# A change to a kernel

A Trainium2 kernel in raw Bass. Each change is traced through the code before it is run; then its result is given, and at the end why.

## The inputs

From the reference program:

~~~python
kernel_name = 'mk_gps_d1_gnn_r8_30fe5f'
~~~

The reference program's inputs, by name, type and shape:

~~~text
x: float32 [12500, 256]
src: int32 [212500]
dst: int32 [212500]
edge_weight: float32 [212500]
L0_gnn_weight_l: float32 [256, 256]
L0_gnn_bias_l: float32 [256]
L0_gnn_weight_r: float32 [256, 256]
L0_gnn_bias_r: float32 [256]
L0_mix_Wqkv: float32 [256, 768]
L0_mix_Wproj: float32 [256, 256]
L0_mix_bproj: float32 [256]
L0_mix_ln_g: float32 [256]
L0_mix_ln_b: float32 [256]
L0_mix_Wg1: float32 [256, 64]
L0_mix_bg1: float32 [64]
L0_mix_Wg2: float32 [64, 256]
L0_mix_bg2: float32 [256]
L0_ffn_gamma: float32 [256]
L0_ffn_beta: float32 [256]
L0_ffn_Wr: float32 [256, 8]
L0_ffn_br: float32 [8]
L0_ffn_W1: float32 [8, 256, 512]
L0_ffn_b1: float32 [8, 512]
L0_ffn_W2: float32 [8, 512, 256]
L0_ffn_b2: float32 [8, 256]
~~~

## The kernel

This version passes the check below. Parts that the changes do not touch are left out, as marked.

~~~python
from contextlib import ExitStack
import numpy as np
import concourse.bass as bass
from concourse import mybir
F32 = mybir.dt.float32
BF16 = mybir.dt.bfloat16
I32 = mybir.dt.int32
U32 = mybir.dt.uint32
ALU = mybir.AluOpType
ACT = mybir.ActivationFunctionType
AX_X = mybir.AxisListType.X
P = 128
N, D = 12500, 256
E = 212500
NH, HD = 8, 32
GH = 64
NE, HID = 8, 512
EPS = 1e-5
TILES = -(-N // P)
LAST = N - (TILES - 1) * P
PAIRS = TILES // 2
NPAD = TILES * P
HALF = D // P
HC = HID // P
CHUNK_GROUP = 16
WINDOW = 8
BATCH = 4
SPAN = P // 2
# ... lines 29 to 32 left out
BFULL = E // (BATCH * P)
ETILES = CHUNKS // P
EFULL = E // P
NACC = 4
TRASH = NPAD
AGG_ROWS = NPAD + P
assert NPAD <= P * P
assert TILES % 2 == 0 and CHUNKS % P == 0 and CHUNK_GROUP % NACC == 0
CAP = 2 * P
BLOCKS = -(-NPAD // CAP) + NE - 1
# ... lines 43 to 48 stand in the diff
    with ExitStack() as ctx:
        def sb(name, shape, dt=F32):
# ... lines 51 to 59 stand in the diff
        nodes = sb("nodes", [P, TILES])
        base = sb("base", [P, 2 * NE])
        run = sb("run", [P, 2 * NE])
        offset = sb("offset", [1, 2, BLOCKS], I32)[:].rearrange("p m q -> p (m q)")
        expert = sb("expert", [1, 2, BLOCKS], I32)[:].rearrange("p m q -> p (m q)")
        ones = sb("ones", [P, P])
        zeros = sb("zeros", [P, 512])
# ... lines 67 to 69 left out
        both = sb("both", [P, SPAN], BF16)
        iotaf = sb("iotaf", [P, P])
        wtf = sb("wtf", [P, CHUNKS])
        dsti = sb("dsti", [P, CHUNKS], I32)
        locf = sb("locf", [P, CHUNKS])
        base_row = sb("window_base", [1, CHUNKS // WINDOW], I32)
        general = sb("general_group", [1, GROUPS], I32)
# ... lines 77 to 83 stand in the diff
            wk = mid.enter_context(nc.sbuf_tensor("wk", [P, HALF, D], F32))
# ... lines 85 to 94 stand in the diff
            return ctx.enter_context(nc.semaphore(name))
        raw = {k: ctx.enter_context(nc.sbuf_tensor(f"raw_{k}", [P, ETILES, P], dt))
               for k, dt in (("src", I32), ("dst", I32), ("wt", F32))}
        flt = {k: ctx.enter_context(nc.sbuf_tensor(f"flt_{k}", [P, ETILES, P], F32)) for k in ("src", "dst", "loc")}
        srcf, wtf, dsti, locf = edges["src"], edges["weight"], edges["dst"], edges["local"]
        def sb(name, shape, dt=F32):
            return ctx.enter_context(nc.sbuf_tensor(name, shape, dt))
# ... lines 102 to 136 left out
        def _(sp):
# ... lines 138 to 146 left out
            for half in (0, SPAN):
# ... lines 148 to 151 left out
                at = half + BFULL % SPAN
# ... lines 153 to 159 left out
            sp.dma_start(scratch["base"].rearrange("(t w) -> t w", t=ETILES), wbase_i[0:ETILES, :]).then_inc(s_plan, 16)
            sp.dma_start(scratch["general"].rearrange("(t w) -> t w", t=ETILES), ggen[0:ETILES, :]).then_inc(s_plan, 16)
            sp.wait_ge(s_plan, 32)
            sp.dma_start(edges["base"][:], scratch["base"].rearrange("(a w) -> a w", a=1)).then_inc(s_plan, 16)
# ... lines 164 to 166 left out
        def _(dve):
# ... lines 168 to 170 left out
            nc.vector.memset(zeros[:], 0.0).then_inc(s_clear, 1)
            nc.vector.memset(raw_end[:], NPAD).then_inc(s_clear, 1)
            nc.vector.memset(wide[:, BFULL // SPAN:BTILES, :], 0).then_inc(s_clear, 1)
            nc.vector.memset(ones[:], 1.0).then_inc(s_const, 1)
# ... lines 175 to 213 left out
            step(nc.vector.tensor_scalar(tgen[:], tfit[:], -1.0, 1.0, ALU.mult, ALU.add))
# ... lines 215 to 219 left out
            for i in range(ETILES):
                last = nc.vector.scalar_tensor_tensor(out=flt["loc"][:, i, :], in0=edges["iota"][:], scalar=tgen[:, i:i + 1],
                                                      in1=flt["loc"][:, i, :], op0=ALU.mult, op1=ALU.add)
# ... lines 223 to 233 left out
            step(nc.vector.tensor_copy(edges["packed"][:], wide[:]),
                 nc.vector.tensor_tensor(edges["both"][:], ident[:, 0:SPAN], ident[:, SPAN:P], ALU.add))
        @block.gpsimd
        def _(pool):
            nc.gpsimd.iota(edges["iota"][:], pattern=[[1, P]], base=0, channel_multiplier=0,
                           allow_small_or_imprecise_dtypes=True).then_inc(s_pool, 1)
            pool.wait_ge(s_const, 1)
            nc.gpsimd.affine_select(out=ident[:], in_=ones[:], compare_op=ALU.is_equal, fill=0.0, base=0,
                                    pattern=[[-1, P]], channel_multiplier=1).then_inc(s_const, 1)
            nc.gpsimd.iota(prior[:], pattern=[[0, P]], base=TRASH, channel_multiplier=1,
# ... lines 244 to 249 stand in the diff
                           allow_small_or_imprecise_dtypes=True)
            nc.gpsimd.iota(nodes[:], pattern=[[P, TILES]], base=0, channel_multiplier=1,
                           allow_small_or_imprecise_dtypes=True)
            for a in (base, run):
                nc.gpsimd.iota(a[:], pattern=[[0, 2], [REGION, NE]], base=0, channel_multiplier=0,
                               allow_small_or_imprecise_dtypes=True)
            nc.gpsimd.iota(iota8[:], pattern=[[1, NE]], base=0, channel_multiplier=0,
                           allow_small_or_imprecise_dtypes=True)
            pool.wait_ge(s_pool, 2)
            nc.gpsimd.affine_select(out=prior[:], in_=prior[:], compare_op=ALU.is_ge, fill=0.0, base=-1,
                                    pattern=[[-1, P]], channel_multiplier=1).then_inc(s_pool, 1)
        @block.tensor
        def _(pe):
# ... lines 263 to 265 left out
            nc.tensor.transpose(psum[4][:, 0:P], low[:], ident[:]).then_inc(s_wturn, 1)
            nc.tensor.transpose(psum[5][:, 0:P], high[:], ident[:]).then_inc(s_wturn, 1)
            pe.wait_ge(s_win, WBAD)
            nc.tensor.matmul(psum[6][:, 0:1], ones[:], wbad[:], start=True, stop=True).then_inc(s_wturn, 1)
            pe.wait_ge(s_win, WPLAN)
            nc.tensor.transpose(psum[4][:, P:2 * P], cbase[:], ident[:]).then_inc(s_wturn, 1)
            nc.tensor.transpose(psum[5][:, P:2 * P], cfit[:], ident[:]).then_inc(s_wturn, 1)
            pe.wait_ge(s_win, WLOCAL)
            n = 0
            for i in range(ETILES):
                for a in (flt["src"], flt["dst"], raw["wt"], flt["loc"]):
                    if n >= 4:
                        pe.wait_ge(s_taken, n - 3)
                    nc.tensor.transpose(psum[n % 4][:, 0:P], a[:, i, :], ident[:]).then_inc(s_turn, 1)
                    n += 1
def first(i):
    return isinstance(i, int) and i == 0
def norm_phase(nc, t, scratch, psum, ident, zeros, gscale, kmax, wk):
    with ExitStack() as ctx:
        def sb(name, shape, dt=F32):
            return ctx.enter_context(nc.sbuf_tensor(name, shape, dt))
        def sem(name):
            return ctx.enter_context(nc.semaphore(name))
# ... lines 289 to 319 left out
        T = [psum[0], psum[1]]
        H = [psum[2], psum[3]]
# ... lines 322 to 329 left out
        def _(sp):
# ... lines 331 to 344 left out
            def clear(i, tiles=2):
                for acc in scratch["agg"]:
                    sp.dma_start(acc[bass.ds(i * 2 * P, tiles * P), :].rearrange("(a p) d -> p a d", p=P),
                                 zeros[:, 0:tiles * D].rearrange("p (a d) -> p a d", a=tiles)).then_inc(s_zeroed, 16)
            def body(k, u):
                load(k, u)
                clear(2 * k + u)
# ... lines 352 to 355 left out
        def _(dve):
            nc.vector.memset(kmax2[:], -3.0e38).then_inc(s_max, 1)
            def normalise(k, u):
# ... lines 359 to 374 left out
                nc.vector.tensor_scalar(vare[:, u], mv[:, u, :, 1], EPS, None, ALU.add).then_inc(s_step, 1)
# ... lines 376 to 378 left out
                nc.vector.reciprocal(rstd[:, bass.ds(2 * i, 2)], std[:, u]).then_inc(s_step, 1)
# ... lines 380 to 397 left out
            def body(k, u):
                normalise(k, u)
                if not first(k):
                    maximum(k - 1, u)
# ... lines 402 to 410 left out
            nc.vector.tensor_scalar(gvar[:], gvar[:], EPS, None, ALU.add).then_inc(s_fin, 1)
# ... lines 412 to 459 left out
            def body(k, u):
                turn(k, u)
                if not (first(k) and u == 0):
                    product(*before(k, u))
# ... lines 464 to 466 left out
        def _(act):
# ... lines 468 to 474 left out
            def emit(k, u):
# ... lines 476 to 479 left out
                nc.scalar.copy(flat(hrow[:, u]), H[u][:, :]).then_inc(s_h, 1)
            def body(k, u):
                i = 2 * k + u
                act.wait_ge(s_step, 4 * i + 3)
                nc.scalar.activation(std[:, u], vare[:, u], ACT.Sqrt).then_inc(s_std, 1)
                unload(k, u)
                if not first(k):
                    emit(k - 1, u)
# ... lines 488 to 492 left out
def edge_mix_phase(nc, t, scratch, psum, ident, prior, trash, ones, zeros, gscale, edges, kmax, wk):
    with ExitStack() as ctx:
        def sb(name, shape, dt=F32):
            return ctx.enter_context(nc.sbuf_tensor(name, shape, dt))
        def sem(name):
            return ctx.enter_context(nc.semaphore(name))
# ... lines 499 to 509 left out
        C = psum[1]
        M = [psum[2], psum[3]]
# ... lines 512 to 521 left out
        s_add = [sem(f"e_added{r}") for r in range(NACC)]
# ... lines 523 to 552 left out
        x1 = sb("x1", [P, 2, D])
# ... lines 554 to 604 left out
        def _(sp):
            for dst, src in weights:
                sp.dma_start(dst, src, allow_slow_non_contiguous=True).then_inc(s_w, 16)
            def load_window(g, h):
# ... lines 609 to 612 left out
                with sp.If(gen == 0):
                    at = sp.value_load(edges["base"][0:1, bass.ds(2 * g + h, 1)], min_val=0, max_val=NPAD - P)
                    sp.dma_start(rows[:, WINDOW * h, :], scratch["h"][bass.ds(at, P), :]).then_inc(s_rows[h], 16)
                    sp.nop(nofuse=True).then_inc(s_rows[h], HALF_ROWS - 16)
            def load_tile(i, s):
# ... lines 618 to 620 left out
                at = bass.ds(i * 2 * P + s * P, P)
                sp.dma_start(xr[:, 0, s, :], scratch["xn"][at, :]).then_inc(s_x2[s], 16)
                sp.dma_start(xT[:, 0, s, :, :].rearrange("p a c -> p (a c)"), scratch["xnT"][at, :]).then_inc(s_x2[s], 16)
# ... lines 624 to 671 left out
        def _(pool):
# ... lines 673 to 680 left out
            def group(g, last=False):
                for j in range(CHUNK_GROUP):
# ... lines 683 to 687 left out
                    if not (first(g) and b == 0):
                        pool.wait_ge(s_add[r], 16 * (NB * g + b))
                    pool.nop(nofuse=True)
                    pool.indirect_dma_start(scratch["agg"][r][:, :],
                                            bass.IndirectOffsetOnAxis(ap=sidx[:, j:j + 1], axis=0),
                                            msg[:, j % (2 * BATCH), :], None, compute_op=ALU.add).then_inc(s_add[r], 16)
# ... lines 694 to 701 left out
            for r in range(NACC):
                pool.wait_ge(s_add[r], 16 * CHUNKS // NACC)
        @block.vector
        def _(dve):
# ... lines 706 to 725 left out
                    nc.vector.tensor_scalar(pick[:, b % 2, q, :], edges["iota"][:], locf[:, bass.ds(BATCH * nb + q, 1)],
                                            None, ALU.is_equal)
# ... lines 728 to 740 left out
            def add_rows(g, b, last):
                nb = NB * g + b
                dve.wait_ge(s_E, nb + 1)
                if not first(g):
                    for r in range(NACC):
                        dve.wait_ge(s_add[r], 16 * (nb - 3))
# ... lines 747 to 750 left out
                if b % 2 == 1 and not last:
                    h = b // 2
                    dve.wait_ge(s_rows[h], HALF_ROWS * (g + 1))
                    nc.vector.tensor_copy(gidx[:, WINDOW * h:WINDOW * (h + 1)],
                                          dsti[:, bass.ds(CHUNK_GROUP * (g + 1) + WINDOW * h, WINDOW)]).then_inc(s_gidx, 1)
# ... lines 756 to 765 left out
            def gate_apply(k, u):
# ... lines 767 to 771 left out
                nc.vector.scalar_tensor_tensor(out=oT[:].rearrange("p a c -> p (a c)"),
                                               in0=tg[:].rearrange("p a c -> p (a c)"), scalar=1.0,
                                               in1=psum[6][:, :], op0=ALU.add, op1=ALU.mult).then_inc(s_o, 1)
            def residual(k, u, last=False):
# ... lines 776 to 780 left out
                nc.vector.tensor_tensor(x1[:].rearrange("p a d -> p (a d)"), xr[:, u].rearrange("p a d -> p (a d)"),
                                        psum[5][:, :], ALU.add).then_inc(s_x1, 1)
# ... lines 783 to 819 left out
        def _(pe):
# ... lines 821 to 838 left out
            def spread(g, b):
# ... lines 840 to 843 left out
                nc.tensor.matmul(B[b % 2][:, :], edges["both"][:, bass.ds(NB * (g % per) + b, 1)].to_broadcast([P, P]),
                                 edges["packed"][:, bass.ds(g // per, 1), :], start=True, stop=True).then_inc(s_B, 1)
            def combine(g, b):
# ... lines 847 to 850 left out
                for q in range(BATCH):
                    mm = nc.tensor.matmul(C[:, q * P:(q + 1) * P], pick[:, b % 2, q, :], Emat[:, b % 2, q, :],
                                          start=True, stop=True)
                mm.then_inc(s_C, 1)
            def message(g, b, p, gen):
# ... lines 856 to 862 left out
                for q in (2 * p, 2 * p + 1):
                    slot = WINDOW * h + gen * (BATCH * b + q - WINDOW * h)
                    mm = nc.tensor.matmul(M[p][:, (q % 2) * D:(q % 2 + 1) * D], Cmat[:, b % 2, q, :],
                                          rows[:, bass.ds(slot, 1), :], start=True, stop=True)
                mm.then_inc(s_sum, 1)
            def keys(i, s):
# ... lines 869 to 874 left out
                nc.tensor.matmul(psum[4][:, 0:D], ones[0:1, :], nmax[:], start=False, stop=True).then_inc(s_k, 1)
# ... lines 876 to 886 left out
            def gate_hidden(k, u, last=False):
# ... lines 888 to 891 left out
                for s in range(2):
                    for a in range(HALF):
                        mm = nc.tensor.matmul(psum[4][:, s * GH:(s + 1) * GH], xT[:, u, s, a, :], wg1s[:, a, :],
                                              start=(a == 0), stop=(a == HALF - 1))
                mm.then_inc(s_hg, 1)
            def gate_turn(k, u):
                pe.wait_ge(s_ge, 2 * k + u + 1)
                pe.nop(nofuse=True)
                for s in range(2):
                    mm = nc.tensor.transpose(psum[4][0:GH, (s + 1) * P:(s + 2) * P], hg[:, s, :], ident[:])
                mm.then_inc(s_ht, 1)
            def gate_out(k, u):
# ... lines 904 to 907 left out
                for a in range(HALF):
                    mm = nc.tensor.matmul(psum[5][:, a * D:(a + 1) * D], wg2[:, a * P:(a + 1) * P],
                                          hgT[:].rearrange("p s c -> p (s c)"), start=True, stop=True)
                mm.then_inc(s_gp, 1)
            def attend(k, u):
# ... lines 913 to 915 left out
                for a in range(HALF):
                    for b in range(HALF):
                        mm = nc.tensor.matmul(psum[6][:, a * D:(a + 1) * D], M1[:, b, a * P:(a + 1) * P], xT[:, u, :, b, :],
                                              start=(b == 0), stop=(b == HALF - 1))
                mm.then_inc(s_op, 1)
            def project(k, u, s):
# ... lines 922 to 925 left out
                for a in range(HALF):
                    mm = nc.tensor.matmul(bank, oT[:, a, s * P:(s + 1) * P], wproj[:, a, :], start=(a == 0),
                                          stop=(a == HALF - 1))
                if s == 1:
                    mm.then_inc(s_p, 1)
# ... lines 931 to 964 left out
            for a in range(HALF):
                for b in range(HALF):
                    mm = nc.tensor.matmul(psum[4][:, a * D:(a + 1) * D], GTs[:, b, a * P:(a + 1) * P], wv[:, b, :],
                                          start=(b == 0), stop=(b == HALF - 1))
            mm.then_inc(s_ctx, 1)
            pe.wait_ge(s_cv, 3)
            for a in range(HALF):
                for b in range(HALF):
                    mm = nc.tensor.matmul(psum[6][:, a * D:(a + 1) * D], wqT[:, b, a * P:(a + 1) * P], cm[:, b, :],
                                          start=(b == 0), stop=(b == HALF - 1))
            mm.then_inc(s_ctx, 1)
# ... lines 976 to 984 left out
        def _(act):
# ... lines 986 to 991 left out
            def take(g, b, p):
                nb = NB * g + b
                act.wait_ge(s_sum, 2 * nb + p + 1)
                if not (first(g) and b < 2):
                    for r in (2 * p, 2 * p + 1):
                        act.wait_ge(s_add[r], 16 * (nb - 1))
                at = BATCH * (b % 2) + 2 * p
                nc.scalar.copy(msg[:, at:at + 2, :].rearrange("p q c -> p (q c)"), M[p][:, :]).then_inc(s_msg, 1)
# ... lines 1000 to 1005 left out
            def gelu(k, u):
# ... lines 1007 to 1010 left out
                nc.scalar.activation(hg[:], hp[:], ACT.Gelu).then_inc(s_ge, 1)
# ... lines 1012 to 1017 left out
            def tanh(k, u):
# ... lines 1019 to 1022 left out
                for a in range(HALF):
                    last = nc.scalar.activation(tg[:, a, :], psum[5][:, a * D:(a + 1) * D], ACT.Tanh,
                                                bias=bg2h[:, a:a + 1], scale=0.5)
# ... lines 1026 to 1040 left out
            with act.Fori(1, PAIRS) as g:
                group(g, exp_steps(g))
            over_mix_pairs(act, lambda k, u: group(PAIRS + 2 * k + u, mix_steps(k, u)))
            with act.Fori(2 * PAIRS, GROUPS) as g:
# ... lines 1045 to 1047 left out
def over_pairs(engine, body):
# ... lines 1049 to 1052 left out
    with engine.Fori(2, PAIRS // 2) as k:
        body(k, 0)
        body(k, 1)
    if PAIRS % 2:
        body(PAIRS // 2, 0)
def before(k, s):
# ... lines 1059 to 1065 stand in the diff
        def sem(name):
            return ctx.enter_context(nc.semaphore(name))
        xin = sb("r_xin", [P, 2, 2, D])
        agg = [sb(f"r_agg{r}", [P, 2, 2, D]) for r in range(NACC)]
        half = sb("r_half", [P, 2, 2, D])
        x1 = sb("r_x1", [P, 2, 2, D])
        z = sb("r_z", [P, 2, 2, ROW])
        xf = sb("r_xf", [P, 2, HALF, 2 * P])
        pos = sb("r_pos", [P, 2, 2, 2], I32)
        posf = sb("r_posf", [P, 4])
        idxf = sb("r_idxf", [P, 2, 2])
        hot = sb("r_hot", [P, 2, 2, NE], BF16)
# ... lines 1078 to 1084 stand in the diff
        std = sb("r_std", [P, 2, 2])
        scl = sb("r_scl", [P, 2, 2])
        lg = sb("r_lg", [P, 2, NE])
        top = sb("r_top", [P, 2, NE])
        idx = sb("r_idx", [P, 2, NE], U32)
# ... lines 1090 to 1102 left out
        s_ld = [sem(f"r_loaded{s}") for s in range(2)]
# ... lines 1104 to 1106 left out
        s_st = sem("r_stat_step")
# ... lines 1108 to 1113 left out
        s_lg = sem("r_route_step")
        s_hot = sem("r_one_hots")
        s_bits = sem("r_bit_matrices")
        s_rank = sem("r_ranks")
# ... lines 1118 to 1123 stand in the diff
        R = [psum[4], psum[5]]
        block = ctx.enter_context(nc.Block())
        @block.sync
        def _(sp):
            for dst, src in ((gamma[:], t["L0_ffn_gamma"].rearrange("(a p) -> p a", p=P)),
# ... lines 1129 to 1135 left out
                sp.dma_start(dst, src, allow_slow_non_contiguous=True).then_inc(s_w, 16)
            def load(k, s):
                i = 2 * k + s
                if not first(k):
                    sp.wait_ge(s_sum, 4 * i - 4)
                    sp.nop(nofuse=True)
                sp.dma_start(xT[:, s].rearrange("p c a r -> p c (a r)"), pair_of(scratch["xnT"], i)).then_inc(s_ldT[s], 16)
                sp.dma_start(xin[:, s], pair_of(scratch["x1"], i)).then_inc(s_ld[s], 16)
                for r in range(NACC):
                    sp.dma_start(agg[r][:, s], pair_of(scratch["agg"][r], i)).then_inc((s_ld if r < 2 else s_ld2)[s], 16)
            def store_x1(k, s):
                sp.wait_ge(s_sum, 4 * (2 * k + s) + 4)
                sp.nop(nofuse=True)
                sp.dma_start(pair_of(scratch["x1"], 2 * k + s), x1[:, s]).then_inc(s_x1st[s], 16)
            def body(k, s):
                if not (isinstance(k, int) and 2 * k + s == PAIRS - 1):
# ... lines 1152 to 1165 stand in the diff
        @block.gpsimd
        def _(pool):
            def add_half(k, s):
                i = 2 * k + s
# ... lines 1170 to 1172 left out
                nc.gpsimd.tensor_tensor(half[:, s], agg[2][:, s], agg[3][:, s], ALU.add).then_inc(s_half, 1)
            def body(k, s):
                if not (isinstance(k, int) and 2 * k + s == PAIRS - 1):
                    add_half(*((k, 1) if s == 0 else (k + 1, 0)))
                if not (first(k) and s == 0):
                    send(*before(k, s))
            def send(k, s):
                i = 2 * k + s
                pool.wait_ge(s_pos, 5 * i + 5)
                for c in range(2):
                    for m in range(2):
                        if not (first(k) and s == 0 and c == 0):
                            pool.wait_ge(s_sent[m], 16 * (2 * i + c))
                        pool.nop(nofuse=True)
                        pool.indirect_dma_start(scratch["table"][m][:, :],
                                                bass.IndirectOffsetOnAxis(ap=pos[:, s, c, m:m + 1], axis=0),
# ... lines 1189 to 1195 left out
        def _(dve):
            nc.vector.tensor_copy(lowerb[:], lower[:])
            nc.vector.tensor_copy(onesb[:], ones[:]).then_inc(s_bits, 1)
            dve.wait_ge(s_w, 128)
            nc.vector.tensor_tensor(bsum[:], brows[:, 0, :], brows[:, 1, :], ALU.add).then_inc(s_bias, 1)
            dve.wait_ge(s_bias, 1)
            nc.vector.tensor_tensor(bsum[:], bsum[:], brows[:, 2, :], ALU.add).then_inc(s_bias, 1)
            def gather_sums(k, s):
                i = 2 * k + s
                dve.wait_ge(s_ld[s], 48 * k + 48)
# ... lines 1206 to 1208 left out
                nc.vector.tensor_tensor(x1[:, s], xin[:, s], agg[0][:, s], ALU.add).then_inc(s_sum, 1)
                dve.wait_ge(s_sum, 4 * i + 1)
                nc.vector.tensor_tensor(x1[:, s], x1[:, s], agg[1][:, s], ALU.add).then_inc(s_sum, 1)
                dve.wait_ge(s_sum, 4 * i + 2)
                dve.wait_ge(s_half, i + 1)
                nc.vector.tensor_tensor(x1[:, s], x1[:, s], half[:, s], ALU.add).then_inc(s_sum, 1)
# ... lines 1215 to 1217 left out
                nc.vector.tensor_tensor(flat, flat, LIN[s][:, :], ALU.add).then_inc(s_sum, 1)
            def statistics(k, s):
# ... lines 1220 to 1223 left out
                last.then_inc(s_st, 1)
                dve.wait_ge(s_st, 3 * i + 1)
# ... lines 1226 to 1228 left out
                last.then_inc(s_st, 1)
                dve.wait_ge(s_st, 3 * i + 2)
                nc.vector.tensor_scalar(vs[:, s], mv[:, s, :, 1], 1.0 + EPS, EPS * EPS, ALU.mult, ALU.add).then_inc(s_st, 1)
# ... lines 1232 to 1270 left out
            def position(k, s):
# ... lines 1272 to 1278 left out
                nc.vector.tensor_tensor(run[:], run[:], R[s][:, 4 * NE:6 * NE], ALU.add).then_inc(s_pos, 1)
                nc.vector.tensor_tensor(place[:], place[:], hot[:], ALU.mult).then_inc(s_pos, 1)
                dve.wait_ge(s_pos, 5 * i + 3)
                nc.vector.tensor_reduce(posf[:], place[:].rearrange("p c m e -> p (c m) e"), AX_X, ALU.add).then_inc(s_pos, 1)
# ... lines 1283 to 1287 left out
            def body(k, s):
                gather_sums(k, s)
                statistics(k, s)
                if not (first(k) and s == 0):
                    route(*before(k, s))
                    position(*before(k, s))
                normalise(k, s)
# ... lines 1295 to 1298 left out
        def _(pe):
# ... lines 1300 to 1302 left out
            def linear(k, s, c):
# ... lines 1304 to 1311 left out
                mm = nc.tensor.matmul(bank, ones[0:1, :], bsum[:], start=False, stop=True)
                if c == 1:
                    mm.then_inc(s_lin, 1)
            def turn(k, s):
# ... lines 1316 to 1319 left out
                for c in range(2):
                    for a in range(HALF):
                        mm = nc.tensor.transpose(T[s][:, a * D + c * P:a * D + (c + 1) * P],
                                                 z[:, s, c, a * P:(a + 1) * P], ident[:])
                mm.then_inc(s_T, 1)
            def logits(k, s):
# ... lines 1326 to 1329 left out
                for c in range(2):
# ... lines 1331 to 1333 left out
                    mm = nc.tensor.matmul(bank, ones[0:1, :], br[:], start=False, stop=True)
                mm.then_inc(s_L, 1)
# ... lines 1336 to 1347 left out
            def body(k, s):
                more = not (isinstance(k, int) and 2 * k + s == PAIRS - 1)
                after = (k, 1) if s == 0 else (k + 1, 0)
                if not (first(k) and s == 0):
                    rank(*before(k, s))
                if more:
                    linear(*after, 0)
                turn(k, s)
                if more:
                    linear(*after, 1)
                logits(k, s)
# ... lines 1359 to 1363 left out
        def _(act):
            def body(k, s):
                i = 2 * k + s
                act.wait_ge(s_st, 3 * i + 3)
                nc.scalar.activation(std[:, s], vs[:, s], ACT.Sqrt).then_inc(s_std, 1)
                act.wait_ge(s_T, i + 1)
                if not first(k):
                    act.wait_ge(s_L, i - 1)
                for a in range(HALF):
# ... lines 1373 to 1387 stand in the diff
        blocks = sb("p_blocks", [1, 2, NE])
        upto = sb("p_upto", [1, 2, NE])
        past = sb("p_past", [1, 2, BLOCKS, NE])
        taken = sb("p_taken", [1, 2, BLOCKS, NE])
        pe_ = sb("p_expert", [1, 2, BLOCKS])
        po = sb("p_offset", [1, 2, BLOCKS])
        pt = sb("p_blocks_before", [1, 2, BLOCKS])
        s_v = sem("p_step")
        s_fill = sem("p_fill_ready")
        s_st = [sem(f"p_filled{m}") for m in range(2)]
        block = ctx.enter_context(nc.Block())
        @block.vector
        def _(dve):
            done = [0]
            def step(*ins):
                for i in ins:
                    i.then_inc(s_v, 1)
                done[0] += len(ins)
# ... lines 1406 to 1414 stand in the diff
            step(nc.vector.tensor_scalar(whole[:], whole[:], CAP.bit_length() - 1, None, ALU.arith_shift_right))
            step(nc.vector.tensor_copy(blocks[:].rearrange("p m e -> p (m e)"), whole[:]))
            step(nc.vector.tensor_copy(upto[:], blocks[:]))
            for e in range(1, NE):
                step(nc.vector.tensor_tensor(upto[:, :, e], upto[:, :, e], upto[:, :, e - 1], ALU.add))
            turns = iotaq[0:1, :].rearrange("p (q a) -> p q a", a=1).to_broadcast([1, BLOCKS, NE])
            def both(what):
                step(*[what(m) for m in range(2)])
            both(lambda m: nc.vector.tensor_tensor(past[:, m], turns, upto[:, m:m + 1, :].to_broadcast([1, BLOCKS, NE]), ALU.is_ge))
            both(lambda m: nc.vector.tensor_tensor(taken[:, m], past[:, m], blocks[:, m:m + 1, :].to_broadcast([1, BLOCKS, NE]), ALU.mult))
            both(lambda m: nc.vector.tensor_reduce(pe_[:, m], past[:, m], AX_X, ALU.add))
            both(lambda m: nc.vector.tensor_reduce(pt[:, m], taken[:, m], AX_X, ALU.add))
            both(lambda m: nc.vector.tensor_tensor(pt[:, m], iotaq[0:1, :], pt[:, m], ALU.subtract))
# ... lines 1428 to 1434 stand in the diff
            engine.nop(nofuse=True)
# ... lines 1436 to 1444 stand in the diff
            fill_up(sp, 0)
# ... lines 1446 to 1462 stand in the diff
        share = sb("x_share", [P, 2, 2])
        node = sb("x_node", [P, 2, 2], I32)
        y = sb("x_y", [P, 2, 2, D])
        gamma = sb("x_gamma", [P, HALF])
        beta = sb("x_beta", [P, HALF])
        H = [psum[r] for r in range(HC)]
        Y = [psum[HC], psum[HC + 1]]
# ... lines 1470 to 1476 stand in the diff
        s_share = sem("x_share")
        s_H = sem("x_hidden")
        s_g = sem("x_gelu")
# ... lines 1480 to 1486 stand in the diff
        def over_blocks(engine, body):
            body(0, 0, 0)
            body(0, 1, 0)
# ... lines 1490 to 1523 stand in the diff
                         scratch["x1"][0:lines * 11, :].rearrange("(a b) d -> a (b d)", b=11)).then_inc(s_out, 16)
            sp.dma_start(out[lines * 11:N, :], scratch["x1"][lines * 11:N, :]).then_inc(s_out, 16)
            sp.wait_ge(s_out, 32)
        @block.tensor
        def _(pe):
            def turn(k, s):
# ... lines 1530 to 1532 left out
                    pe.wait_ge(s_xf, q - 1)
                for c in range(2):
                    for a in range(HALF):
                        mm = nc.tensor.transpose(T[s][:, a * D + c * P:a * D + (c + 1) * P],
                                                 zin[:, s, c, a * P:(a + 1) * P], ident[:])
# ... lines 1538 to 1551 stand in the diff
                if not first(k):
                    pe.wait_ge(s_yb, q - 1)
                for c in range(HC):
# ... lines 1555 to 1562 stand in the diff
        @block.scalar
        def _(act):
            act.wait_ge(s_w, 32)
            def features(k, s):
                q = 2 * k + s
                act.wait_ge(s_T, q + 1)
                if not first(k):
                    act.wait_ge(s_H, HC * (q - 1))
                for a in range(HALF):
                    last = nc.scalar.activation(xf[:, s, a, :], T[s][:, a * D:(a + 1) * D], ACT.Identity,
                                                bias=beta[:, a:a + 1], scale=gamma[:, a:a + 1])
# ... lines 1574 to 1589 stand in the diff
            over_blocks(act, body)
        @block.vector
# ... lines 1592 to 1606 stand in the diff
                for c in range(2):
                    nc.vector.tensor_scalar(y[:, s, c, :], y[:, s, c, :], share[:, s, c:c + 1], None,
                                            ALU.mult).then_inc(s_y, 1)
            over_blocks(dve, body)
        @block.gpsimd
        def _(pool):
            def body(k, s, m):
# ... lines 1614 to 1625 stand in the diff
        'L0_mix_Wg2', 'L0_mix_bg2', 'L0_ffn_gamma', 'L0_ffn_beta', 'L0_ffn_Wr', 'L0_ffn_br', 'L0_ffn_W1',
        'L0_ffn_b1', 'L0_ffn_W2', 'L0_ffn_b2']
def kernel(**inputs):
    import numpy as _np
# ... lines 1630 to 1634 left out
    for name in _INS:
        a = _np.ascontiguousarray(inputs[name])
        arrays[f"in_{name}_dram"] = a
        t[name] = nc.dram_tensor(f"in_{name}_dram", a.shape, _mybir.dt.from_np(a.dtype), kind="ExternalInput").ap()
    def internal(name, shape, dtype=_mybir.dt.float32):
        return nc.dram_tensor(name, shape, dtype, kind="Internal").ap()
    scratch = {"xn": internal("xn_rows", (NPAD, D)), "xnT": internal("xn_turned", (NPAD, D)),
               "h": internal("h_rows", (NPAD, D)), "x1": internal("x1_rows", (AGG_ROWS, D)),
               "base": internal("window_bases", (CHUNKS // WINDOW,), _mybir.dt.int32),
               "general": internal("general_groups", (GROUPS,), _mybir.dt.int32),
               "b1": internal("b1_turned", (NE, P, HC)),
               "table": [internal(f"table{m}", (NE * REGION + CAP, ROW)) for m in range(2)],
               "agg": [internal(f"agg{r}", (AGG_ROWS, D)) for r in range(NACC)]}
    out = nc.dram_tensor("out_0_dram", (N, D), _mybir.dt.float32, kind="ExternalOutput").ap()
# ... lines 1649 to 1651 left out
~~~

## The check

Each version is built for the chip and then run in the instruction-level simulator with its race detector on. The run must end, and the outputs must be finite and agree with the reference within bounds. A version can fail by a data race, a semaphore race, a deadlock, NaN or inf, wrong values, a read of memory that it has not written, or a refusal by the build. The simulator fills memory that was never written with NaN and refuses most reads of bytes that still belong to an earlier tile.

## Change 1, to the kernel above

~~~diff
--- before.py
+++ after.py
@@ -43,6 +43,10 @@
 BLOCKS += BLOCKS % 2
 REGION = NPAD + CAP
 ROW = D + 3
+SPARE = BLOCKS - NPAD // CAP
+FILLS = NE + SPARE
+X1_ROWS = NPAD + FILLS * CAP
+TABLE_ROWS = NE * REGION + SPARE * CAP
 TAIL_GROUPS = GROUPS - 2 * PAIRS
 assert TAIL_GROUPS >= 3
 def build(nc, t, scratch, out):
@@ -51,9 +55,13 @@
             return ctx.enter_context(nc.sbuf_tensor(name, shape, dt))
         def sem(name):
             return ctx.enter_context(nc.semaphore(name))
+        scratch = dict(scratch, x1=nc.dram_tensor("x1_rows_and_trash", (X1_ROWS, D), F32, kind="Internal").ap(),
+                       table=[nc.dram_tensor(f"expert_table{m}", (TABLE_ROWS, ROW), F32, kind="Internal").ap()
+                              for m in range(2)])
         ident = sb("ident", [P, P])
         prior = sb("prior", [P, P])
         trash = sb("trash", [P, 1])
+        fill_at = sb("fill_at", [P, FILLS * 2])
         iota8 = sb("iota8", [P, NE])
         lower = sb("lower", [P, P])
         iotaq = sb("iotaq", [P, BLOCKS])
@@ -77,7 +85,7 @@
         psum = [ctx.enter_context(nc.psum_tensor(f"bank{i}", [P, 512], F32)) for i in range(8)]
         edges = dict(src=srcf, packed=packed, both=both, iota=iotaf, weight=wtf, dst=dsti, local=locf,
                      base=base_row, general=general)
-        setup_phase(nc, ctx, t, scratch, psum, ident, prior, trash, iota8, ones, zeros,
+        setup_phase(nc, ctx, t, scratch, psum, ident, prior, trash, fill_at, iota8, ones, zeros,
                     lower, iotaq, nodes, base, run, edges)
         with ExitStack() as mid:
             kmax = mid.enter_context(nc.sbuf_tensor("kmax", [P, D], F32))
@@ -85,10 +93,12 @@
             norm_phase(nc, t, scratch, psum, ident, zeros, gscale, kmax, wk)
             edge_mix_phase(nc, t, scratch, psum, ident, prior, trash, ones, zeros, gscale,
                            edges, kmax, wk)
-        route_phase(nc, t, scratch, psum, ident, ones, zeros, iota8, lower, run, nodes)
-        plan_phase(nc, scratch, iotaq, base, run, offset, expert, trash)
-        expert_phase(nc, t, scratch, out, psum, ident, offset, expert)
-def setup_phase(nc, outer, t, scratch, psum, ident, prior, trash, iota8, ones, zeros,
+        ffn = dict(w2=sb("ffn_w2", [P, NE * HC, D]),
+                   b1=sb("ffn_b1", [P, NE * HC]), b2=sb("ffn_b2", [P, NE, D]))
+        route_phase(nc, t, scratch, psum, ident, ones, zeros, iota8, lower, run, nodes, ffn)
+        plan_phase(nc, scratch, iotaq, base, run, offset, expert, fill_at)
+        expert_phase(nc, t, scratch, out, psum, ident, offset, expert, ffn)
+def setup_phase(nc, outer, t, scratch, psum, ident, prior, trash, fill_at, iota8, ones, zeros,
                 lower, iotaq, nodes, base, run, edges):
     with ExitStack() as ctx:
         def sem(name):
@@ -244,6 +254,8 @@
                            allow_small_or_imprecise_dtypes=True).then_inc(s_pool, 1)
             nc.gpsimd.iota(trash[:], pattern=[[0, 1]], base=TRASH, channel_multiplier=1,
                            allow_small_or_imprecise_dtypes=True)
+            nc.gpsimd.iota(fill_at[:], pattern=[[P, FILLS * 2]], base=NPAD, channel_multiplier=1,
+                           allow_small_or_imprecise_dtypes=True)
             nc.gpsimd.affine_select(out=lower[:], in_=ones[:], compare_op=ALU.is_ge, fill=0.0, base=-1,
                                     pattern=[[1, P]], channel_multiplier=-1)
             nc.gpsimd.iota(iotaq[:], pattern=[[1, BLOCKS]], base=0, channel_multiplier=0,
@@ -1059,7 +1071,7 @@
     return (k, 0) if s == 1 else (k - 1, 1)
 def pair_of(a, i, width=2 * P):
     return a[bass.ds(i * width, width), :].rearrange("(a p) d -> p a d", p=P)
-def route_phase(nc, t, scratch, psum, ident, ones, zeros, iota8, lower, run, nodes):
+def route_phase(nc, t, scratch, psum, ident, ones, zeros, iota8, lower, run, nodes, ffn):
     with ExitStack() as ctx:
         def sb(name, shape, dt=F32):
             return ctx.enter_context(nc.sbuf_tensor(name, shape, dt))
@@ -1078,7 +1090,6 @@
         lowerb = sb("r_lower", [P, P], BF16)
         onesb = sb("r_ones", [P, P], BF16)
         place = sb("r_place", [P, 2, 2, NE])
-        b1c = sb("r_b1c", [P, NE, HC])
         stat = sb("r_stat", [P, 2, 6])
         mv = sb("r_mv", [P, 2, 2, 2])
         vs = sb("r_vs", [P, 2, 2])
@@ -1118,6 +1129,7 @@
         s_pos = sem("r_positions")
         s_sent = [sem(f"r_sent{m}") for m in range(2)]
         s_aux = sem("r_aux")
+        s_ffn = sem("r_expert_weights")
         s_x1st = [sem(f"r_x1_stored{s}") for s in range(2)]
         T = [psum[0], psum[1]]
         L = [psum[2], psum[3]]
@@ -1152,14 +1164,11 @@
                     load(*((k, 1) if s == 0 else (k + 1, 0)))
                 store_x1(k, s)
             load(0, 0)
-            for e in range(NE):
-                sp.dma_start(b1c[:, e, :], t["L0_ffn_b1"][e].rearrange("(c p) -> p c", p=P),
-                             allow_slow_non_contiguous=True).then_inc(s_aux, 16)
-            sp.dma_start(scratch["x1"][TRASH:TRASH + P, :], zeros[:, 0:D]).then_inc(s_aux, 16)
-            sp.wait_ge(s_aux, 16 * (NE + 1))
-            sp.dma_start(scratch["b1"].rearrange("e p c -> p e c"), b1c[:]).then_inc(s_aux, 16)
+            for f in range(FILLS):
+                sp.dma_start(scratch["x1"][NPAD + f * CAP:NPAD + (f + 1) * CAP, :].rearrange("(a p) d -> p a d", p=P),
+                             zeros[:].rearrange("p (a d) -> p a d", a=2)).then_inc(s_aux, 16)
             over_pairs(sp, body)
-            sp.wait_ge(s_aux, 16 * (NE + 2))
+            sp.wait_ge(s_aux, 16 * FILLS)
             for s in range(2):
                 sp.wait_ge(s_x1st[s], 16 * ((PAIRS + 1 - s) // 2))
                 sp.nop(nofuse=True)
@@ -1373,15 +1382,22 @@
                     last = nc.scalar.activation(xf[:, s, a, :], T[s][:, a * D:(a + 1) * D], ACT.Identity,
                                                 bias=beta[:, a:a + 1], scale=gamma[:, a:a + 1])
                 last.then_inc(s_xf, 1)
+            for e in range(NE):
+                act.dma_start(ffn["w2"][:, e * HC:(e + 1) * HC, :],
+                              t["L0_ffn_W2"][e].rearrange("(a p) n -> p a n", p=P)).then_inc(s_ffn, 16)
+                act.dma_start(ffn["b1"][:, e * HC:(e + 1) * HC], t["L0_ffn_b1"][e].rearrange("(c p) -> p c", p=P),
+                              allow_slow_non_contiguous=True).then_inc(s_ffn, 16)
+                act.dma_start(ffn["b2"][:, e, :], t["L0_ffn_b2"][e:e + 1].to_broadcast([P, D])).then_inc(s_ffn, 16)
             act.wait_ge(s_w, 128)
             over_pairs(act, body)
-def plan_phase(nc, scratch, iotaq, base, run, offset, expert, trash):
+            act.wait_ge(s_ffn, 16 * 3 * NE)
+def plan_phase(nc, scratch, iotaq, base, run, offset, expert, fill_at):
     with ExitStack() as ctx:
         def sb(name, shape, dt=F32):
             return ctx.enter_context(nc.sbuf_tensor(name, shape, dt))
         def sem(name):
             return ctx.enter_context(nc.semaphore(name))
-        fill = sb("p_fill", [P, 2, ROW])
+        fill = sb("p_fill", [P, FILLS * 2, ROW])
         ends = sb("p_ends", [1, 2 * NE], I32)
         count = sb("p_count", [1, 2 * NE])
         whole = sb("p_whole", [1, 2 * NE], I32)
@@ -1406,9 +1422,7 @@
                 dve.wait_ge(s_v, done[0])
             nc.vector.memset(fill[:], 0.0).then_inc(s_fill, 1)
             dve.wait_ge(s_fill, 1)
-            for c in range(2):
-                last = nc.vector.tensor_copy(fill[:, c, D:D + 1], trash[:, 0:1])
-            last.then_inc(s_fill, 1)
+            nc.vector.tensor_copy(fill[:, :, D], fill_at[:]).then_inc(s_fill, 1)
             nc.vector.tensor_copy(ends[:], run[0:1, :]).then_inc(s_fill, 1)
             step(nc.vector.tensor_tensor(count[:], run[0:1, :], base[0:1, :], ALU.subtract))
             step(nc.vector.tensor_scalar(whole[:], count[:], float(CAP - 1), None, ALU.add))
@@ -1428,7 +1442,7 @@
             both(lambda m: nc.vector.tensor_scalar(pt[:, m], pt[:, m], float(CAP), None, ALU.mult))
             both(lambda m: nc.vector.tensor_scalar(po[:, m], pe_[:, m], float(REGION), None, ALU.mult))
             both(lambda m: nc.vector.tensor_tensor(po[:, m], po[:, m], pt[:, m], ALU.add))
-            both(lambda m: nc.vector.tensor_scalar(offset[:, m * BLOCKS:(m + 1) * BLOCKS], po[:, m], float(NE * REGION), None, ALU.min))
+            both(lambda m: nc.vector.tensor_scalar(offset[:, m * BLOCKS:(m + 1) * BLOCKS], po[:, m], float(TABLE_ROWS - CAP), None, ALU.min))
             both(lambda m: nc.vector.tensor_scalar(expert[:, m * BLOCKS:(m + 1) * BLOCKS], pe_[:, m], float(NE - 1), None, ALU.min))
         def fill_up(engine, m):
             engine.wait_ge(s_fill, 3)
@@ -1436,9 +1450,10 @@
             table = scratch["table"][m]
             for e in range(NE):
                 at = engine.value_load(ends[0:1, m * NE + e:m * NE + e + 1], min_val=0, max_val=NE * REGION - CAP)
-                engine.dma_start(table[bass.ds(at, CAP), :].rearrange("(a p) d -> p a d", p=P), fill[:]).then_inc(s_st[m], 16)
-            engine.dma_start(table[NE * REGION:NE * REGION + CAP, :].rearrange("(a p) d -> p a d", p=P),
-                             fill[:]).then_inc(s_st[m], 16)
+                engine.dma_start(table[bass.ds(at, CAP), :].rearrange("(a p) d -> p a d", p=P),
+                                 fill[:, 2 * e:2 * e + 2, :]).then_inc(s_st[m], 16)
+            engine.dma_start(table[NE * REGION:TABLE_ROWS, :].rearrange("(a p) d -> p a d", p=P),
+                             fill[:, 2 * NE:, :]).then_inc(s_st[m], 16)
             engine.wait_ge(s_st[m], 16 * (NE + 1))
         @block.sync
         def _(sp):
@@ -1446,17 +1461,15 @@
         @block.scalar
         def _(act):
             fill_up(act, 1)
-def expert_phase(nc, t, scratch, out, psum, ident, offset, expert):
+def expert_phase(nc, t, scratch, out, psum, ident, offset, expert, ffn):
     with ExitStack() as ctx:
         def sb(name, shape, dt=F32):
             return ctx.enter_context(nc.sbuf_tensor(name, shape, dt))
         def sem(name):
             return ctx.enter_context(nc.semaphore(name))
+        w2, b1, b2 = ffn["w2"], ffn["b1"], ffn["b2"]
+        w1 = sb("x_w1", [P, 2, HALF, HID])
         zin = sb("x_zin", [P, 2, 2, ROW])
-        w1 = sb("x_w1", [P, 2, HALF, HID])
-        w2 = sb("x_w2", [P, 2, HC, D])
-        b1 = sb("x_b1", [P, 2, HC])
-        b2 = sb("x_b2", [P, 2, D])
         xf = sb("x_xf", [P, 2, HALF, CAP])
         hT = sb("x_hT", [P, 2, HC, CAP])
         th = sb("x_tanh", [P, 2, 2])
@@ -1470,7 +1483,7 @@
         T = [psum[6], psum[7]]
         s_w = sem("x_norm_weights")
         s_z = [sem(f"x_rows_loaded{s}") for s in range(2)]
-        s_ld = [sem(f"x_weights_loaded{s}") for s in range(2)]
+        s_w1 = [sem(f"x_weights_loaded{s}") for s in range(2)]
         s_T = sem("x_turned")
         s_xf = sem("x_xf")
         s_th = sem("x_tanh")
@@ -1480,7 +1493,7 @@
         s_Y = sem("x_expert_out")
         s_yb = sem("x_out_biased")
         s_y = sem("x_out_weighted")
-        s_add = sem("x_added")
+        s_add = [[sem(f"x_added{s}{c}") for c in range(2)] for s in range(2)]
         s_out = sem("x_out_stored")
         block = ctx.enter_context(nc.Block())
         TOTAL = 2 * BLOCKS
@@ -1490,34 +1503,37 @@
             with engine.Fori(1, BLOCKS // 2) as k:
                 body(k, 0, 0)
                 body(k, 1, 0)
-            with engine.Fori(BLOCKS // 2, BLOCKS - 1) as k:
+            body(BLOCKS // 2, 0, 1)
+            body(BLOCKS // 2, 1, 1)
+            with engine.Fori(BLOCKS // 2 + 1, BLOCKS - 1) as k:
                 body(k, 0, 1)
                 body(k, 1, 1)
             body(BLOCKS - 1, 0, 1)
             body(BLOCKS - 1, 1, 1)
+        def expert_of(engine, q):
+            return engine.value_load(expert[0:1, bass.ds(q, 1)], min_val=0, max_val=NE - 1)
         @block.sync
         def _(sp):
             for dst, src in ((gamma[:], t["L0_ffn_gamma"]), (beta[:], t["L0_ffn_beta"])):
                 sp.dma_start(dst, src.rearrange("(a p) -> p a", p=P), allow_slow_non_contiguous=True).then_inc(s_w, 16)
             def body(k, s, m):
                 q = 2 * k + s
-                at = sp.value_load(offset[0:1, bass.ds(q, 1)], min_val=0, max_val=NE * REGION)
-                e = sp.value_load(expert[0:1, bass.ds(q, 1)], min_val=0, max_val=NE - 1)
+                at = sp.value_load(offset[0:1, bass.ds(q, 1)], min_val=0, max_val=TABLE_ROWS - CAP)
+                e = expert_of(sp, q)
+                if not first(k):
+                    sp.wait_ge(s_H, HC * (q - 1))
+                    sp.nop(nofuse=True)
+                sp.dma_start(w1[:, s], t["L0_ffn_W1"][bass.ds(e, 1)].rearrange("e (a p) n -> p (e a) n", p=P)).then_inc(s_w1[s], 16)
                 if not first(k):
                     sp.wait_ge(s_T, q - 1)
                     sp.nop(nofuse=True)
                     sp.wait_ge(s_share, q - 1)
                     sp.nop(nofuse=True)
                 sp.dma_start(zin[:, s], scratch["table"][m][bass.ds(at, CAP), :].rearrange("(a p) d -> p a d", p=P)).then_inc(s_z[s], 16)
-                if not first(k):
-                    sp.wait_ge(s_yb, q - 1)
-                    sp.nop(nofuse=True)
-                sp.dma_start(w1[:, s], t["L0_ffn_W1"][bass.ds(e, 1)].rearrange("e (a p) n -> p (e a) n", p=P)).then_inc(s_ld[s], 16)
-                sp.dma_start(w2[:, s], t["L0_ffn_W2"][bass.ds(e, 1)].rearrange("e (a p) n -> p (e a) n", p=P)).then_inc(s_ld[s], 16)
-                sp.dma_start(b1[:, s], scratch["b1"][bass.ds(e, 1)].rearrange("e p c -> p (e c)")).then_inc(s_ld[s], 16)
-                sp.dma_start(b2[:, s], t["L0_ffn_b2"][bass.ds(e, 1)].to_broadcast([P, D])).then_inc(s_ld[s], 16)
             over_blocks(sp, body)
-            sp.wait_ge(s_add, 16 * 2 * TOTAL)
+            for s in range(2):
+                for c in range(2):
+                    sp.wait_ge(s_add[s][c], 16 * BLOCKS)
             whole = N // 16 * 16
             lines = 16 * (whole // 16 // 11)
             sp.dma_start(out[0:lines * 11, :].rearrange("(a b) d -> a (b d)", b=11),
@@ -1538,14 +1554,15 @@
                 mm.then_inc(s_T, 1)
             def body(k, s, m):
                 q = 2 * k + s
-                pe.wait_ge(s_ld[s], 64 * k + 64)
+                e = expert_of(pe, q)
+                pe.wait_ge(s_w1[s], 16 * k + 16)
                 pe.wait_ge(s_xf, q + 1)
                 for c in range(HC):
                     if not (first(k) and s == 0):
                         pe.wait_ge(s_g, HC * (q - 1) + c + 1)
                     for a in range(HALF):
-                        mm = nc.tensor.matmul(H[c][:, 0:CAP], w1[:, s, a, c * P:(c + 1) * P], xf[:, s, a, :],
-                                              start=(a == 0), stop=(a == HALF - 1))
+                        mm = nc.tensor.matmul(H[c][:, 0:CAP], w1[:, s, a, c * P:(c + 1) * P],
+                                              xf[:, s, a, :], start=(a == 0), stop=(a == HALF - 1))
                     mm.then_inc(s_H, 1)
                 if not (isinstance(k, int) and q == TOTAL - 1):
                     turn(*((k, 1) if s == 0 else (k + 1, 0)))
@@ -1555,8 +1572,8 @@
                     pe.wait_ge(s_g, HC * q + c + 1)
                     for h in range(2):
                         mm = nc.tensor.matmul(Y[s][:, h * D:(h + 1) * D], hT[:, s, c, h * P:(h + 1) * P],
-                                              w2[:, s, c, :], start=(c == 0 and h == 0), stop=(c == HC - 1),
-                                              skip_group_check=True)
+                                              w2[:, bass.ds(e * HC + c, 1), :], start=(c == 0 and h == 0),
+                                              stop=(c == HC - 1), skip_group_check=True)
                 mm.then_inc(s_Y, 1)
             turn(0, 0)
             over_blocks(pe, body)
@@ -1574,16 +1591,17 @@
                 last.then_inc(s_xf, 1)
             def body(k, s, m):
                 q = 2 * k + s
+                e = expert_of(act, q)
                 act.wait_ge(s_z[s], 16 * k + 16)
                 if not first(k):
                     act.wait_ge(s_share, q - 1)
                 nc.scalar.activation(th[:, s], zin[:, s, :, D + 1 + m], ACT.Tanh, scale=0.5).then_inc(s_th, 1)
-                act.wait_ge(s_ld[s], 64 * k + 64)
                 for c in range(HC):
                     act.wait_ge(s_H, HC * q + c + 1)
                     if c == 0 and not first(k):
                         act.wait_ge(s_Y, q - 1)
-                    nc.scalar.activation(hT[:, s, c, :], H[c][:, 0:CAP], ACT.Gelu, bias=b1[:, s, c:c + 1]).then_inc(s_g, 1)
+                    nc.scalar.activation(hT[:, s, c, :], H[c][:, 0:CAP], ACT.Gelu,
+                                         bias=b1[:, bass.ds(e * HC + c, 1)]).then_inc(s_g, 1)
                 if not (isinstance(k, int) and q == TOTAL - 1):
                     features(*((k, 1) if s == 0 else (k + 1, 0)))
             features(0, 0)
@@ -1592,15 +1610,17 @@
         def _(dve):
             def body(k, s, m):
                 q = 2 * k + s
+                e = expert_of(dve, q)
                 dve.wait_ge(s_th, q + 1)
                 if not first(k):
-                    dve.wait_ge(s_add, 32 * (q - 1))
+                    for c in range(2):
+                        dve.wait_ge(s_add[s][c], 16 * k)
                 nc.vector.tensor_copy(node[:, s], zin[:, s, :, D])
                 nc.vector.tensor_scalar(share[:, s], th[:, s], 0.5, 0.5, ALU.mult, ALU.add).then_inc(s_share, 1)
-                dve.wait_ge(s_ld[s], 64 * k + 64)
                 dve.wait_ge(s_Y, q + 1)
                 for c in range(2):
-                    last = nc.vector.tensor_tensor(y[:, s, c, :], Y[s][:, c * D:(c + 1) * D], b2[:, s], ALU.add)
+                    last = nc.vector.tensor_tensor(y[:, s, c, :], Y[s][:, c * D:(c + 1) * D],
+                                                   b2[:, bass.ds(e, 1), :].rearrange("p a d -> p (a d)"), ALU.add)
                 last.then_inc(s_yb, 1)
                 dve.wait_ge(s_yb, q + 1)
                 dve.wait_ge(s_share, q + 1)
@@ -1614,12 +1634,15 @@
                 q = 2 * k + s
                 for c in range(2):
                     pool.wait_ge(s_y, 2 * q + c + 1)
-                    if not (first(k) and s == 0 and c == 0):
-                        pool.wait_ge(s_add, 16 * (2 * q + c))
                     pool.nop(nofuse=True)
+                    if isinstance(k, int) and k == BLOCKS // 2 and s == 0 and c == 0:
+                        for ss in range(2):
+                            for cc in range(2):
+                                pool.wait_ge(s_add[ss][cc], 16 * (BLOCKS // 2))
+                                pool.nop(nofuse=True)
                     pool.indirect_dma_start(scratch["x1"][:, :],
                                             bass.IndirectOffsetOnAxis(ap=node[:, s, c:c + 1], axis=0),
-                                            y[:, s, c, :], None, compute_op=ALU.add).then_inc(s_add, 16)
+                                            y[:, s, c, :], None, compute_op=ALU.add).then_inc(s_add[s][c], 16)
             over_blocks(pool, body)
 _INS = ['x', 'src', 'dst', 'edge_weight', 'L0_gnn_weight_l', 'L0_gnn_bias_l', 'L0_gnn_weight_r', 'L0_gnn_bias_r',
         'L0_mix_Wqkv', 'L0_mix_Wproj', 'L0_mix_bproj', 'L0_mix_ln_g', 'L0_mix_ln_b', 'L0_mix_Wg1', 'L0_mix_bg1',
~~~

### Trace

1. Hunks in order.
- Constants: SPARE, FILLS, X1_ROWS, TABLE_ROWS.
- build: new DRAM `x1` and `table`, new SBUF `fill_at`.
- `ffn` holds w2, b1 and b2, allocated after `mid` closes; signatures follow.
- setup: an iota into `fill_at`.
- route: `b1c` goes, `s_ffn` comes; SP zeroes FILLS slabs of x1; ACT loads 24 weight pieces.
- plan: `fill` grows to FILLS*2 columns, the offset clamp moves, and the fill DMAs take separate slices.
- expert: w2/b1/b2 are resident and indexed by a register; `s_ld` becomes `s_w1`; `s_add` becomes four semaphores; block BLOCKS//2 is peeled; pool waits become one barrier.

2. Constants. TILES = 98, NPAD = 12544, 12544/256 = 49, so BLOCKS = 49+7 = 56, already even. SPARE = 7, FILLS = 15, X1_ROWS = 12544+3840 = 16384. REGION = 12800 and TABLE_ROWS = 102400+1792 = 104192. `assert NPAD <= P * P` is untouched.

3. Is `fill_at` in range and written in time? The iota gives 12544 + 128j + p for j up to 29, so the largest value is 16383, the last row of x1. The values are exact in fp32. Pool writes it in setup, and the first reader is the DVE copy in plan, several blocks later. `fill[:, :, D]` is [P,30] and so is `fill_at[:]`. That copy follows `dve.wait_ge(s_fill, 1)`; the two increments after it bring s_fill to 3, which `fill_up` awaits.

4. Fill DMAs. Expert e takes `fill[:, 2 * e:2 * e + 2, :]`, naming 256 x1 rows of its own. The spare slab is 1792 rows, 14 chunks, and `fill[:, 2 * NE:, :]` has 30-16 = 14. The largest `at` is 7*12800+12544 = 102144; plus 256 it ends at 102400, where the spare slab starts. No overlap.

5. Which rows does a spare block read? For q past the total, pe_ = 8 and pt = q - total, so the offset is 102400 + 256(q - total). At least 12500 nodes are counted per choice, so total is at least 49 and the index is at most 6: 103936, equal to TABLE_ROWS - CAP. Each spare block therefore has its own slab, and the clamp never merges two.

6. Can two accumulates in flight name one row? In one m, a node has one table row. An expert's partial last block takes fewer than 256 fill rows, each once, from the expert's own slab. Spare blocks use rows of slabs 8 to 14. So all rows scattered within one m are distinct, both c halves included. This matters, because the Trainium skill, on DMA, says that an accumulate beside another access of the same bytes can lose data unless the earlier semaphore is awaited.

7. Between m = 0 and m = 1 the rows repeat. The Pool body at k = 28, s = 0, c = 0 waits every `s_add[ss][cc]` for 16*28 = 448. Blocks k = 0..27 add exactly 28 times 16 to each. The peeled call passes a Python int, so the test is true there. Later scatters are issued after it on the same queue. The loops cover 0, 1..27, 28, 29..54 and 55, with no gap. That closes the cross-choice hazard.

8. Do the four semaphores race? At k = 1 DVE waits `s_add[s][c]` for 16, at k = 29 for 464, at k = 55 for 880: each means all earlier scatters of that slot landed in full. Only then are `node` and `y` rewritten and s_y raised, and Pool issues the next scatter of that slot only after s_y. So one DMA at most is in flight per semaphore. The final SP waits are 16*56 = 896 on all four before x1 is copied out.

9. Removed `s_ld` waits on ACT and DVE covered b1 and b2; the PE one covered w1 and w2. Who now writes w2, b1 and b2? ACT issues 3*8 = 24 DMAs in route, and the final wait is `act.wait_ge(s_ffn, 16 * 3 * NE)` = 384, the full total. The readers are two blocks later. The block-end join is what carries this to PE and DVE, as for the x1 stores ended by SP waits. The layout `(a p) n -> p a n` gives index e*4+c, which matches `w2[:, bass.ds(e * HC + c, 1), :]`; the maximum is 31 of 32.

10. w1 reuse. SP at q waits s_H for 4(q-1), meaning blocks 0..q-2 finished their hidden matmuls, so slot s is free. At q = 2 that is 4. PE waits s_w1[s] for 16k+16, one DMA per k. zin still waits s_T and s_share at q-1; the share increment follows the node copy, and share follows th, so all three readers are covered.

11. Could this order deadlock? PE in body q needs zin q+1 for `turn`; SP needs s_H for block q-1 and share for q-1. Share q-1 needs the DVE body of q-2 and the scatter of q-3. All lie behind block q. Pool's barrier needs only DMAs already issued. ACT's `s_Y` wait at q-1 is also behind. No cycle appears.

12. Legality. A register-indexed moving operand of shape [P,1,D] stands in `rows[:, bass.ds(slot, 1), :]` already. A register-indexed pointer scalar stands on DVE as `locf[:, bass.ds(...)]`; ACT's bias form is new, and the Trainium skill says bias may be a [128,1] pointer without excluding a register address. b2 on DVE merges a size-one dimension, giving [P,D] against a PSUM [P,D]: one PSUM input, one SBUF input. `expert` is written in plan, before any `value_load`.

13. Zeroing x1: 15 DMAs of 256 rows cover 12544..16384, awaited as `16 * FILLS`. They are disjoint from `store_x1`, which ends at 12544. `zeros` is [P,512], which splits into 2 by 256.

14. Space. ffn is 32768+128+8192 = 41088 bytes; fill is 30*259*4 = 31080. Expert buffers drop about 8 KiB of w2. wk and kmax are gone by then. Printed route buffers come to around 45 KiB. Some persistent sizes are left out, but nothing printed approaches 208 KiB. Edge-phase growth is only the 120 bytes of fill_at.

15. Weighing. No fault follows from the printed lines. The riskiest new access is the unordered accumulate into `scratch["x1"]`; distinct slabs close it within a choice and the 448 waits close it between choices. A residual risk is a detector that treats indirect scatters as whole-tensor writes, or a builder limit on the register-indexed bias. The forecast is a pass.

Verdict before the run: it passes the check (chance of passing: 80 in 100).

### Result

The version passed the check. It also gave the right result on a Trainium2 chip.

## Why change 1 passed

A near version was refused by the build:

~~~text
AssertionError: a register-held lhsT / LDWEIGHTS address is not supported with float32 operands
  line 1538, in expert_phase: @block.tensor
  line 1573, in _: over_blocks(pe, body)
  line 1501, in over_blocks: body(0, 0, 0)
  line 1558, in body: mm = nc.tensor.matmul(H[c][:, 0:CAP], w1[:, bass.ds(e * HALF + a, 1), c * P:(c + 1) * P],
~~~

From that version to this one:

~~~diff
--- before.py
+++ after.py
@@ -94,5 +94,5 @@
             edge_mix_phase(nc, t, scratch, psum, ident, prior, trash, ones, zeros, gscale,
                            edges, kmax, wk)
-        ffn = dict(w1=sb("ffn_w1", [P, NE * HALF, HID]), w2=sb("ffn_w2", [P, NE * HC, D]),
+        ffn = dict(w2=sb("ffn_w2", [P, NE * HC, D]),
                    b1=sb("ffn_b1", [P, NE * HC]), b2=sb("ffn_b2", [P, NE, D]))
         route_phase(nc, t, scratch, psum, ident, ones, zeros, iota8, lower, run, nodes, ffn)
@@ -1384,6 +1384,4 @@
                 last.then_inc(s_xf, 1)
             for e in range(NE):
-                act.dma_start(ffn["w1"][:, e * HALF:(e + 1) * HALF, :],
-                              t["L0_ffn_W1"][e].rearrange("(a p) n -> p a n", p=P)).then_inc(s_ffn, 16)
                 act.dma_start(ffn["w2"][:, e * HC:(e + 1) * HC, :],
                               t["L0_ffn_W2"][e].rearrange("(a p) n -> p a n", p=P)).then_inc(s_ffn, 16)
@@ -1393,5 +1391,5 @@
             act.wait_ge(s_w, 128)
             over_pairs(act, body)
-            act.wait_ge(s_ffn, 16 * 4 * NE)
+            act.wait_ge(s_ffn, 16 * 3 * NE)
 def plan_phase(nc, scratch, iotaq, base, run, offset, expert, fill_at):
     with ExitStack() as ctx:
@@ -1470,5 +1468,6 @@
         def sem(name):
             return ctx.enter_context(nc.semaphore(name))
-        w1, w2, b1, b2 = ffn["w1"], ffn["w2"], ffn["b1"], ffn["b2"]
+        w2, b1, b2 = ffn["w2"], ffn["b1"], ffn["b2"]
+        w1 = sb("x_w1", [P, 2, HALF, HID])
         zin = sb("x_zin", [P, 2, 2, ROW])
         xf = sb("x_xf", [P, 2, HALF, CAP])
@@ -1485,4 +1484,5 @@
         s_w = sem("x_norm_weights")
         s_z = [sem(f"x_rows_loaded{s}") for s in range(2)]
+        s_w1 = [sem(f"x_weights_loaded{s}") for s in range(2)]
         s_T = sem("x_turned")
         s_xf = sem("x_xf")
@@ -1520,4 +1520,9 @@
                 q = 2 * k + s
                 at = sp.value_load(offset[0:1, bass.ds(q, 1)], min_val=0, max_val=TABLE_ROWS - CAP)
+                e = expert_of(sp, q)
+                if not first(k):
+                    sp.wait_ge(s_H, HC * (q - 1))
+                    sp.nop(nofuse=True)
+                sp.dma_start(w1[:, s], t["L0_ffn_W1"][bass.ds(e, 1)].rearrange("e (a p) n -> p (e a) n", p=P)).then_inc(s_w1[s], 16)
                 if not first(k):
                     sp.wait_ge(s_T, q - 1)
@@ -1551,4 +1556,5 @@
                 q = 2 * k + s
                 e = expert_of(pe, q)
+                pe.wait_ge(s_w1[s], 16 * k + 16)
                 pe.wait_ge(s_xf, q + 1)
                 for c in range(HC):
@@ -1556,5 +1562,5 @@
                         pe.wait_ge(s_g, HC * (q - 1) + c + 1)
                     for a in range(HALF):
-                        mm = nc.tensor.matmul(H[c][:, 0:CAP], w1[:, bass.ds(e * HALF + a, 1), c * P:(c + 1) * P],
+                        mm = nc.tensor.matmul(H[c][:, 0:CAP], w1[:, s, a, c * P:(c + 1) * P],
                                               xf[:, s, a, :], start=(a == 0), stop=(a == HALF - 1))
                     mm.then_inc(s_H, 1)
~~~

The place where this version could most easily have broken is the operand addressed by the expert register. The weights w2, b1 and b2 become resident and are indexed by `e`, and everything depends on which matmul operand takes that index. Here `w1` keeps its two slots: the stationary operand is `w1[:, s, a, c * P:(c + 1) * P]`, and SP fetches the block's expert into slot `s` by a DMA whose DRAM source carries the register.

The near version kept w1 resident and passed `w1[:, bass.ds(e * HALF + a, 1), c * P:(c + 1) * P]` as lhsT. `sb` defaults to F32, so the build stopped with "a register-held lhsT / LDWEIGHTS address is not supported with float32 operands". That rule comes from the message. The register-held `w2[:, bass.ds(e * HC + c, 1), :]` is float32 too, but it is the moving operand, and `rows[:, bass.ds(slot, 1), :]` already stood in that role in the edge phase.

The slot copy needs its own ordering. SP waits `s_H` for `HC * (q - 1)` before overwriting slot `s`, and PE waits `s_w1[s]` for `16 * k + 16` before reading it.

The scatters hold through distinct fill rows within one choice and the four waits for `16 * (BLOCKS // 2)`, 448, between choices. No run shows the kernel without them.

The trace in hindsight. The forecast was right. Steps 6 to 8 decided it for the scatters and step 10 for the w1 slots.

Step 12 checked the moving operand and the bias but never asked about lhsT, the operand the near version's message concerns.

One figure is off: step 14 puts the printed route buffers at around 45 KiB, but the printed `r_` declarations add up to about 37 KiB, which leaves its conclusion standing. The result settles step 15's two doubts: the detector accepted the scatters and the build accepted the register-indexed bias. The chip result was right too.

Step 9 rested on the block-end join, which no printed line states. Step 14 rested on partly unseen sizes; recounted, its 41088 and 31080 bytes hold.

To carry over. When weights become resident and are picked by a register, check which matmul operand carries the register: this build refuses it on a float32 lhsT and accepts it on the moving side. A slot kept for lhsT then needs a reuse wait before its DMA and an arrival wait before its matmul.
